# A change to a kernel

A Trainium2 kernel in raw Bass. Each change is traced through the code before it is run; then its result is given, and at the end why.

## The inputs

From the reference program:

~~~python
kernel_name = 'mk_gnn_preln_d4_gnn_r8_6bb0fb'
~~~

The reference program's inputs, by name, type and shape:

~~~text
x: float32 [256, 768]
src: int32 [8192]
dst: int32 [8192]
edge_type_3: int32 [8192]
L0_gnn_query_embs: float32 [8, 64, 768]
L0_gnn_W_rel1: float32 [3, 768, 768]
L0_gnn_W_root1: float32 [768, 768]
L0_gnn_b1: float32 [768]
L0_gnn_W_rel2: float32 [3, 768, 768]
L0_gnn_W_root2: float32 [768, 768]
L0_gnn_b2: float32 [768]
L0_gnn_Wg: float32 [768, 1536]
L0_gnn_bg: float32 [768]
L0_gnn_Wq: float32 [768, 1536]
L0_gnn_bq: float32 [768]
L1_gnn_W1: float32 [768, 768]
L1_gnn_a_src1: float32 [8, 96]
L1_gnn_a_dst1: float32 [8, 96]
L1_gnn_b1: float32 [768]
L1_gnn_W2: float32 [768, 768]
L1_gnn_a_src2: float32 [1, 768]
L1_gnn_a_dst2: float32 [1, 768]
L1_gnn_b2: float32 [768]
L2_gnn_W1: float32 [768, 2048]
L2_gnn_att_src1: float32 [4, 512]
L2_gnn_att_dst1: float32 [4, 512]
L2_gnn_b1: float32 [2048]
L2_gnn_W2: float32 [2048, 768]
L2_gnn_att_src2: float32 [1, 768]
L2_gnn_att_dst2: float32 [1, 768]
L2_gnn_b2: float32 [768]
L3_gnn_W: float32 [768, 768]
L3_gnn_b: float32 [768]
~~~

## The kernel

This version passes the check below. Parts that the changes do not touch are left out, as marked.

~~~python
from contextlib import ExitStack
import concourse.bass as bass
from concourse import mybir
F32 = mybir.dt.float32
F32R = mybir.dt.float32r
BF16 = mybir.dt.bfloat16
FP16 = mybir.dt.float16
I32 = mybir.dt.int32
ALU = mybir.AluOpType
ACT = mybir.ActivationFunctionType
AX = mybir.AxisListType
P = 128
N = 256
NT = N // P
D = 768
KT = D // P
R = 3
E = 8192
ET = E // P
B = 8
NB = N // B
# ... lines 22 to 24 left out
EPS_SM = 1e-16
NO_EDGE = -1e30
SLOPE = 0.2
BLK = 6 * 256
H1, C1 = 8, 96
H2, C2W = 4, 512
CT2 = H2 * C2W // P
# ... lines 32 to 38 left out
ROOT = (12, 33)
# ... lines 40 to 57 stand in the diff
CPB = 2 * KT
GC = 4
# ... lines 60 to 68 stand in the diff
        def alloc(stack, name, shape, dt=F32):
            return stack.enter_context(nc.sbuf_tensor(name, shape, dt))
# ... lines 71 to 75 left out
        cnt = alloc(ctx, "cnt", [P, NT, N])
        cntS = alloc(ctx, "cntS", [P, NT, N], F32R)
        mask = alloc(ctx, "mask", [P, 2, NT, N])
        bcol = alloc(ctx, "bcol", [P, 48 + NB])
# ... lines 80 to 86 left out
        identity = eye[:, 0, 0:P]
        eyeR = alloc(ctx, "eyeR", [P, P], F32R)
        warm = alloc(ctx, "warm", [P, 2])
# ... lines 90 to 103 left out
        first = l0.enter_context(ExitStack())
# ... lines 105 to 135 left out
        gl = ctx.enter_context(ExitStack())
        x = alloc(gl, "x", [P, NT, D])
# ... lines 138 to 143 stand in the diff
        alp = alloc(gl, "alp", [P, 2, NT, 24])
        al = alloc(gl, "al", [P, 2, NT, 8])
        mx = alloc(gl, "mx", [P, NT, 8])
        xs = alloc(gl, "xs", [P, NT, 8])
        ms = alloc(gl, "ms", [P, NT, 8])
        bb = alloc(gl, "bb", [P, NT, 16])
        zsel = alloc(gl, "zsel", [P, N], F32R)
# ... lines 151 to 156 stand in the diff
        zr = alloc(gl, "zr", [P, NT])
        ys = gl.enter_context(ExitStack())
        arow1 = alloc(ys, "arow1", [P, 2, H2 * C2W])
# ... lines 160 to 162 left out
        ptH = alloc(ys, "ptH", [P, PS_, NT, N], F32R)
        ptL = alloc(ys, "ptL", [P, PS_, NT, N], F32R)
# ... lines 165 to 167 left out
        tmp = alloc(zs, "tmp", [P, 4, 256])
        arow2 = alloc(zs, "arow2", [P, 2, D])
# ... lines 170 to 173 left out
        ps = ctx.enter_context(nc.psum_tensor("ps", [P, 8, 512], F32))
        def banks(a, n):
            return ps[:, a:a + n, :].rearrange("p a b -> p (a b)")
        def f(ap):
            return ap.bitcast(F32)
        sems = {}
        for name in """warm_ready ld_x ld_eye ld_const ld_sel ld_edge ld_q ld_bcol w_hi w_lo w_used chain achain pchain
                ln_var ln_std ln_h lnT lnH lnL edges_ready oh_ready src_ready oh_used counts_mm cr_ready cnt_ready
                eyeR_ready zsel_step zsel_ready zero_step ones_ready colsum_mm cntT_mm mask_ready deg_ready sdeg cn_ready qT_ready qg_hi qg_lo
                rel_hi rel_lo root_mm root_sum root_h h2_ready hg_hi hg_lo sel_ready lhs_q lhs_c0 lhs_c1 lhs_c2 lhs_in lhs_in1 z_ready sig_ready mul_ready fold_ready red_done acc_copied qi_mm
# ... lines 184 to 190 stand in the diff
            return sems[name]
# ... lines 192 to 197 left out
        def root_bank(ot):
# ... lines 199 to 206 stand in the diff
            pe.matmul(dst, a[0], b[0], start=start, stop=False, **kw)
            pe.matmul(dst, a[0], b[1], start=False, stop=False, **kw)
            return pe.matmul(dst, a[1], b[0], start=False, stop=stop, **kw)
        def wblock(i, k, w, p=P):
            s = i % SPL
            return tuple(t[0:p, s, 0:k * w].rearrange("p (k w) -> p k w", k=k) for t in (wH, wL))
        block = ctx.enter_context(nc.Block())
        @block.sync
        def _(sp):
            sp.dma_start(edge_i[:], ins["edges"].rearrange("k p t -> p k t")).then_inc(S("ld_edge"), 16)
# ... lines 217 to 264 left out
        def _(pe):
            def w_wait(i):
                pe.wait_ge(S("w_lo"), i + 1)
# ... lines 268 to 278 left out
            def keep_warm(n, bank):
                for _ in range(n):
                    pe.matmul(ps[:, bank, :], ones[:], cntS[:, :, :].rearrange("p t n -> p (t n)"),
                              start=True, stop=True)
            def natural(i, bank, a, fresh=None):
                w_wait(i)
# ... lines 285 to 288 left out
                for n, (t, kt) in enumerate(pairs):
                    if fresh and n % 4 == 0:
                        pe.wait_ge(S(fresh[0]), fresh[1] + n // 4 + 1)
                    m = mm3(pe, ps[:, bank, t * 256:(t + 1) * 256],
# ... lines 293 to 318 stand in the diff
                    pe.wait_ge(S("src_ready"), by_act)
# ... lines 320 to 489 left out
            def row(dst, pair_, k):
                one = eyeR[:, k:k + 1].broadcast_to([P, P])
                pe.matmul(dst, one, pair_[0], start=True, stop=False)
                return pe.matmul(dst, one, pair_[1], start=False, stop=True)
            def attention_T(a, heads, gs, zg, cw, nct, done, order):
                heads0, steps0, pairs0, inv0 = done
                keep_warm(W_AL, 5)
                pe.wait_ge(S("al_ready"), a + 1)
                for t in range(NT):
# ... lines 499 to 505 stand in the diff
                    if h % 2:
# ... lines 507 to 513 stand in the diff
                    m.then_inc(S("bT_mm"), 1)
# ... lines 515 to 518 left out
                def sums(h):
                    q = h // zg
                    pe.wait_ge(S("pt_lo"), nh[0] + h + 1)
# ... lines 522 to 551 left out
                for step in order.split():
# ... lines 553 to 557 left out
                    else:
                        {"s": sums, "o": outputs, "z": rzrow}[step[0]](k)
# ... lines 560 to 614 stand in the diff
                natural(GCN + j, j, hT[1], None if j else ("lnL", 9))
# ... lines 616 to 625 left out
        def _(act):
# ... lines 627 to 635 left out
            def table(func):
                act.activation(warm[:, 1:2], warm[:, 0:1], func).then_inc(S("achain"), 1)
                tables[0] += 1
                act.wait_ge(S("achain"), tables[0])
# ... lines 640 to 688 left out
            for g in range(2):
# ... lines 690 to 736 left out
                for j in range(3):
# ... lines 738 to 743 left out
                    if g == 0:
                        act.wait_ge(S("blend_ready"), j + 1)
                        act.copy(hT[0][0][:, 2 * j:2 * j + 2, :], ps[:, 2 * j:2 * j + 2, 0:N]).then_inc(S("hn_hi"), 1)
                    split_hi(WQ[g] + 3 + j + 3)
            nh = [0]
            def tile_hi(src, cols):
                act.copy(hH[:, :, cols:cols + 256], src).then_inc(S("gh_hi"), 1)
            def tiles_natural(i0, n):
                for j in range(n):
# ... lines 753 to 770 stand in the diff
                    act.wait_ge(S("pt_lo"), nh[0] + h - ES + 1)
                act.copy(e[:, h % ES, 1, :], ps[:, bank, N:2 * N]).then_inc(S("row_copied"), 1)
            def exps(h):
                act.wait_ge(S("arg_ready"), nh[0] + h + 1)
                s = h % ES
                for st in range(NT):
                    m = act.activation(e[:, s, st, :], e[:, s, st, :], ACT.Exp, bias=als2[:, st, h:h + 1])
                m.then_inc(S("exps_ready"), 1)
# ... lines 779 to 783 left out
            def attention_T(heads, both, cw, b0, done, i0, order):
# ... lines 785 to 802 left out
                for step in order.split():
                    k = int(step[1])
                    if step[0] == "c":
                        pt_high(k, heads0 + k - PS_ + 1 if k >= PS_ else None)
# ... lines 807 to 838 stand in the diff
            ln(2)
            act.wait_ge(S("lay_half"), 2)
# ... lines 841 to 851 stand in the diff
            load_bias(ins["brow3"])
            ln_relu(3)
            for j in range(3):
                act.wait_ge(S("w_used"), GCN + j + 1)
# ... lines 856 to 858 left out
                m.then_inc(S("gh_hi"), 1)
        @block.gpsimd
        def _(pool):
            def split_lo(i):
                if i >= NBLK:
                    return
                pool.wait_ge(S("w_hi"), i + 1)
                pool.tensor_tensor(wL[:, i % SPL, :], wraw[:, i % RAW, :], f(wH[:, i % SPL, :]), ALU.subtract)\
                    .then_inc(S("w_lo"), 1)
# ... lines 868 to 896 left out
            def attention_T(k0, cw, steps0, i0, order):
                for step in order.split():
# ... lines 899 to 903 left out
                    else:
                        gt_low(k, cw, steps0)
            for i in range(HG[1] + 5, G1A + 3):
                split_lo(i)
            pool.wait_ge(S("x_ready"), 2)
            pool.memset(f(gTH[:, 2:4, :]), 0.0).then_inc(S("zero_step"), 1)
            pool.wait_ge(S("zero_step"), 1)
            zeros = f(gTH[:, 2:4, :])
            for pair_ in (bT, aT, rzT):
                for w in pair_:
                    m = pool.tensor_copy(w[:], zeros if pair_ is bT else zeros[:, 0, :])
            m.then_inc(S("zero_step"), 1)
# ... lines 916 to 929 stand in the diff
        def _(dve):
            steps = [0]
            def link(ins_):
                steps[0] += 1
                ins_.then_inc(S("chain"), 1)
                dve.wait_ge(S("chain"), steps[0])
# ... lines 936 to 952 left out
            def split(dst, src, hi_sem=None, lo_sem=None):
                link(dve.tensor_copy(dst[0], src))
                return dve.tensor_tensor(dst[1], src, f(dst[0]), ALU.subtract)
# ... lines 956 to 1126 left out
            def tile_al(q, cols, arow, per):
                j = cols // 256
                dve.wait_ge(S("gh_hi"), tiles[0] + 1)
                tiles[0] += 1
                for v in range(2):
                    m = dve.tensor_tensor(tmp[:, 2 * v:2 * v + 2, :], q,
                                          arow[:, v, cols:cols + 256].unsqueeze(1).broadcast_to([P, NT, 256]), ALU.mult)
# ... lines 1134 to 1139 stand in the diff
            def tiles_of(n, src, arow, per, *rest):
                for j in range(n):
                    tile_al(src(j), j * 256, arow, per)
# ... lines 1143 to 1162 stand in the diff
                if h % 2 == 0:
                    rows[0] += 1
                    dve.wait_ge(S("als_rows"), rows[0])
                row = ps[:, h // 2, (h % 2) * N:(h % 2 + 1) * N] if heads > 1 else ps[:, 0, 0:N]
# ... lines 1167 to 1182 left out
            def exponents(h, bank):
                k, s = nh[0] + h, h % ES
                dve.wait_ge(S("row_copied"), k + 1)
                for st in range(NT):
                    m = dve.scalar_tensor_tensor(e[:, s, st, :], ps[:, bank, 0:N], als8[:, st, h:h + 1],
                                                 e[:, s, 1, :], ALU.add, ALU.max)
                m.then_inc(S("arg_ready"), 1)
            def weights_of(h, c):
                s = h % ES
                dve.wait_ge(S("exps_ready"), nh[0] + h + 1)
                dve.scalar_tensor_tensor(e[:, s, :, :], e[:, s, :, :], 1.0, c, ALU.min, ALU.mult)\
                   .then_inc(S("pt_ready"), 1)
# ... lines 1195 to 1201 stand in the diff
                    dve.wait_ge(S("zT_mm"), inv0 + q + 1)
# ... lines 1203 to 1206 left out
                    split(tuple(w[0:heads, :] for w in rzT), z32[0:heads, :]).then_inc(S("rzT_ready"), 1)
# ... lines 1208 to 1223 left out
                def elu(p):
                    s = p % SU
                    dve.wait_ge(S("act_u"), steps0 + p + 1)
                    uu, rr = u[0:cw, s, :, :], ru[0:cw, s, :, :]
                    link(dve.tensor_scalar(uu, uu, 1.0, -1.0, ALU.min, ALU.add))
                    link(dve.tensor_tensor(rr, rr, uu, ALU.add))
                    dve.tensor_copy(gTH[0:cw, 2 * p:2 * p + 2, :], rr).then_inc(S("elu_ready"), 1)
                for step in order.split():
                    k = int(step[1])
                    {"x": lambda k: maxima(k, heads, msk), "B": lambda k: terms(k, gs), "T": split_terms,
# ... lines 1234 to 1251 stand in the diff
                scale, b0 = (zr, 0) if scale_z else (dinv, 4)
# ... lines 1253 to 1267 left out
            ln_lo(1)
# ... lines 1269 to 1295 stand in the diff
            ln_lo(3)
            for j in range(3):
                dve.wait_ge(S("gh_hi"), tiles[0] + 1)
# ... lines 1299 to 1305 left out
def kernel(x, src, dst, edge_type_3, L0_gnn_query_embs, L0_gnn_W_rel1, L0_gnn_W_root1, L0_gnn_b1, L0_gnn_W_rel2,
# ... lines 1307 to 1313 left out
    def blocks(w):
# ... lines 1315 to 1338 stand in the diff
    node = np.tile(eye32, (1, 32))
    token = np.repeat(eye32, NB, axis=1)
    arrays = {
        "x": a(x),
        "edges": np.stack([a(src), a(dst), a(edge_type_3)]).reshape(3, P, ET),
        "iota": np.tile(np.arange(R * N, dtype=np.float16), (P, 1)),
        "eye": np.eye(N, dtype=np.float32).reshape(NT, P, N).transpose(1, 0, 2),
        "sel": np.concatenate([node, node, token, token]),
# ... lines 1347 to 1353 stand in the diff
        "brow1": a(L1_gnn_b2), "brow2": a(L2_gnn_b2), "brow3": a(L3_gnn_b),
# ... lines 1355 to 1357 left out
    ins = {k: nc.dram_tensor(f"in_{k}", v.shape, mybir.dt.from_np(v.dtype), kind="ExternalInput").ap()
           for k, v in arrays.items()}
# ... lines 1360 to 1363 left out
~~~

## The check

Each version is built for the chip and then run in the instruction-level simulator with its race detector on. The run must end, and the outputs must be finite and agree with the reference within bounds. A version can fail by a data race, a semaphore race, a deadlock, NaN or inf, wrong values, a read of memory that it has not written, or a refusal by the build. The simulator fills memory that was never written with NaN and refuses most reads of bytes that still belong to an earlier tile. The race detector takes semaphore waits and drains, with what follows from them, as order. Queue order serves between TensorE's matmuls and transposes, except in the row-tile case below; on another engine it does not order a compute instruction's write after an earlier compute instruction's read, whatever the distance. It also counts as data races, when nothing orders them, two engines on one PSUM bank and 32-partition quadrant, reads included; two matmuls from different row tiles of one tiling mode into one bank and quadrant; and two Pool instructions in which different Q7 cores both read or both write the same 16 partitions, the cores being counted from each operand's start partition. A wait on an engine's compute instruction covers its earlier compute instructions. Most reads of SBUF or PSUM bytes last written under another tensor's name are refused, padding included.

## Change 1, to the kernel above

~~~diff
--- before.py
+++ after.py
@@ -40,18 +40,18 @@
 HG = (15, 36)
 WQ = (18, 39)
 G1A, G1B = 45, 48
-G2A, G2B = 52, 60
-GCN = 68
-NBLK = 71
-BYCOL = 5
+G2A, G2B = 51, 59
+GCN = 67
+NBLK = 70
+BY1, BY2 = 3, 5
 UPB = 6
+HW = C1 + 2
 ES = 3
-W_LN, W_AL, W_ALT, W_B, W_BT, W_F, W_AL1, W_B1, W_PT, W_U = 18, 13, 4, (4, 9), (6, 6), 4, 13, 8, 16, 4
+W_LN, W_AL, W_ALT, W_B, W_BT, W_F, W_AL1, W_PT, W_U = 18, 13, 4, (4, 9), (6, 6), 4, 10, 20, 4
 LAGR = 2
 ZR = 3
 PR = 4
 FR = 3
-ngroups = (0, 2, 3, 5)
 PS_ = 3
 SU = 4
 CH = NB * 32
@@ -60,9 +60,12 @@
 UNF = (CPB - 1,)
 FOLDS = [k for k in range(CPB) if k not in UNF]
 NF = len(FOLDS)
-def unit_order(k):
-    return ([(kt, cb) for kt in range(k - BYCOL) for cb in range(3)] +
-            [(kt, cb) for cb in range(3) for kt in range(k - BYCOL, k)])
+def unit_order(k, bycol):
+    return ([(kt, cb) for kt in range(k - bycol) for cb in range(3)] +
+            [(kt, cb) for cb in range(3) for kt in range(k - bycol, k)])
+def column_end(k, bycol, cb):
+    n = unit_order(k, bycol).index((k - 1, cb))
+    return divmod(n, UPB)
 def build(nc, ins, out):
     ctx = ExitStack()
     with ctx:
@@ -138,6 +141,14 @@
         brow = alloc(gl, "brow", [P, D])
         gTH = alloc(gl, "gTH", [P, CT2, N], F32R)
         gTL = alloc(gl, "gTL", [P, CT2, N], F32R)
+        wide = gl.enter_context(ExitStack())
+        hN = alloc(wide, "hN", [P, NT, H1 * HW])
+        pT = alloc(wide, "pT", [P, 2, NT, N])
+        r02 = alloc(wide, "r02", [P, 4, 2, N])
+        uN = alloc(wide, "uN", [P, NT, D])
+        xe = alloc(wide, "xe", [P, NT, 384])
+        b1row = alloc(wide, "b1row", [P, D])
+        wide.close()
         hH = alloc(gl, "hH", [P, NT, H2 * C2W], F32R)
         hL = alloc(gl, "hL", [P, NT, H2 * C2W], F32R)
         hT.append((alloc(gl, "hTH1", [P, KT, N], F32R), alloc(gl, "hTL1", [P, KT, N], F32R)))
@@ -151,6 +162,10 @@
         aT = tuple(alloc(gl, f"aT{q}", [P, N], F32R) for q in "HL")
         bT = tuple(alloc(gl, f"bT{q}", [P, 2, N], F32R) for q in "HL")
         rzT = tuple(alloc(gl, f"rzT{q}", [P, N], F32R) for q in "HL")
+        ald02 = alloc(gl, "ald02", [P, NT, 8])
+        ald08 = alloc(gl, "ald08", [P, NT, 8])
+        c2 = alloc(gl, "c2", [P, NT, 8])
+        rzN = alloc(gl, "rzN", [P, NT, 8])
         als2 = alloc(gl, "als2", [P, NT, 8])
         als8 = alloc(gl, "als8", [P, NT, 8])
         z32 = alloc(gl, "z32", [8, N])
@@ -184,7 +199,8 @@
                 qi_ready qi_hi qi_lo blend_ready row_copied arg_ready th_ready alpha_ready hn_ready hn_hi hn_lo hnT x_res x_ready arow1_in arow2_in brow_in xb_ready
                 col_done gh_hi gh_free gh_lo al_ready alT_mm alT_ready als_rows b_ready bT_mm bT_ready brow_mm exps_ready
                 pt_ready pt_hi pt_lo out_mm out_half zT_mm rzT_ready rz_mm rz_ready u_ready act_u elu_ready gt_ready fin_mm lay_half
-                stored""".split():
+                al_mul rows_mm r02_ready lr_ready mx_step c2_ready ex_ready pT_mm pT_ready outn_mm uN_ready xe_ready eluN_ready gT_mm gT_hi gT_lo
+                b1row_in stored""".split():
             sems[name] = ctx.enter_context(nc.semaphore(name))
         w_in = [ctx.enter_context(nc.semaphore(f"w_in{s}")) for s in range(RAW)]
         def S(name):
@@ -199,8 +215,12 @@
             return 2 * (ot % 4)
         def hn_bank(t):
             return 6 if t == 0 else 0
-        def ubank(cb):
-            return 4 + cb
+        def ubank(layer, cb):
+            return (2 if layer == 1 else 4) + cb
+        def row_bank(p):
+            return (3, 0, 1, 2)[p]
+        def outn_bank(h, dt):
+            return (6 if h < 4 else 0) + dt
         def src_natural(bank):
             return ps[:, bank, :].rearrange("p (t w) -> p t w", t=NT)
         def mm3(pe, dst, a, b, start, stop, **kw):
@@ -293,26 +313,36 @@
                             tuple(h[:, kt, t * P:(t + 1) * P] for h in a), tuple(q[:, kt, :] for q in wb),
                             n == 0 or (kt == 0 and not fresh), kt == KT - 1, skip_group_check=bool(fresh))
                 m.then_inc(S("w_used"), 1)
-            def natural_units(i0, k, kp, steps0, pairs):
+            def unit(i0, n, layer, k, bycol):
+                kt, cb = unit_order(k, bycol)[n]
+                if n % UPB == 0:
+                    w_wait(i0 + n // UPB)
+                wb = wblock(i0 + n // UPB, UPB, 256)
+                for t in range(NT):
+                    m = mm3(pe, ps[:, ubank(layer, cb), t * 256:(t + 1) * 256],
+                            tuple(h[:, kt, t * P:(t + 1) * P] for h in (gTH, gTL)),
+                            tuple(q[:, n % UPB, :] for q in wb), kt == 0 and t == 0, kt == k - 1, skip_group_check=True)
+                if n % UPB == UPB - 1:
+                    m.then_inc(S("w_used"), 1)
+                elif kt == k - 1:
+                    m.then_inc(S("col_done"), 1)
+            def units_1():
+                pe.wait_ge(S("pT_ready"), H1)
+                for n, (kt, cb) in enumerate(unit_order(KT, BY1)):
+                    if n == 7:
+                        elu_transposes(1)
+                    if n in (0, 6, 9, 11):
+                        pe.wait_ge(S("gT_lo"), (0, 6, 9, 11).index(n) + 1)
+                    unit(G1B, n, 1, KT, BY1)
+            def units_2():
                 keep_warm(W_U, 4)
+                pe.wait_ge(S("rz_ready"), H2 // 2)
                 seen = 0
-                pe.wait_ge(S("rz_ready"), pairs)
-                for n, (kt, cb) in enumerate(unit_order(k)):
-                    i = i0 + n // UPB
-                    if n % UPB == 0:
-                        w_wait(i)
+                for n, (kt, cb) in enumerate(unit_order(CT2, BY2)):
                     if kt // 2 >= seen:
-                        pe.wait_ge(S("gt_ready"), steps0 + kt // 2 + 1)
+                        pe.wait_ge(S("gt_ready"), kt // 2 + 1)
                         seen = kt // 2 + 1
-                    wb = wblock(i, UPB, 256, kp)
-                    for t in range(NT):
-                        m = mm3(pe, ps[:, ubank(cb), t * 256:(t + 1) * 256],
-                                tuple(h[0:kp, kt, t * P:(t + 1) * P] for h in (gTH, gTL)),
-                                tuple(q[:, n % UPB, :] for q in wb), kt == 0 and t == 0, kt == k - 1, skip_group_check=True)
-                    if n % UPB == UPB - 1:
-                        m.then_inc(S("w_used"), 1)
-                    elif kt == k - 1:
-                        m.then_inc(S("col_done"), 1)
+                    unit(G2B, n, 3, CT2, BY2)
             def count_tile(t, k, start, stop, by_act=None):
                 pe.wait_ge(S("oh_ready"), t + 1)
                 if by_act is not None:
@@ -499,7 +529,7 @@
                     m = pe.transpose(ps[0:heads, 6, t * P:(t + 1) * P], al[:, 0, t, 0:heads], identity)
                 m.then_inc(S("alT_mm"), 1)
                 keep_warm(W_ALT, 5)
-                pe.wait_ge(S("alT_ready"), a // 2 + 1)
+                pe.wait_ge(S("alT_ready"), 1)
                 pe.wait_ge(S("eyeR_ready"), 1)
                 for h in range(heads):
                     m = row(ps[:, h // 2, (h % 2) * N:(h % 2 + 1) * N], tuple(q[:] for q in aT), h)
@@ -507,7 +537,7 @@
                         m.then_inc(S("als_rows"), 1)
                 for q in range(2):
                     keep_warm(W_B[q], 5 + 2 * q)
-                    pe.wait_ge(S("b_ready"), ngroups[a] + q + 1)
+                    pe.wait_ge(S("b_ready"), q + 1)
                     for t in range(NT):
                         dst = ps[0:2 * gs, 6 + q, (1 - q) * N + t * P:(1 - q) * N + (t + 1) * P]
                         m = pe.transpose(dst, bb[:, t, 2 * gs * q:2 * gs * (q + 1)], identity)
@@ -560,55 +590,91 @@
                 nh[0] += heads
             def drows(a, h, gs):
                 q = h // gs
-                pe.wait_ge(S("bT_ready"), 2 * (a // 2) + q + 1)
+                pe.wait_ge(S("bT_ready"), q + 1)
                 if h >= 2:
                     pe.wait_ge(S("arg_ready"), nh[0] + h - 1)
                 for v in range(2):
                     m = row(ps[:, 4 + h % 2, v * N:(v + 1) * N], tuple(w[:, q, :] for w in bT), v * gs + h % gs)
                 m.then_inc(S("brow_mm"), 1)
+            def score_rows(h, bank, half):
+                for t in range(NT):
+                    m = pe.matmul(ps[:, bank, half * N + t * P:half * N + (t + 1) * P],
+                                  al[:, 0, t, h:h + 1].broadcast_to([P, P]), identity, start=True, stop=True)
+                return m
+            def exp_transposes(n, slot, bank):
+                pe.wait_ge(S("ex_ready"), n + 1)
+                for st in range(NT):
+                    for dt in range(NT):
+                        m = pe.transpose(ps[:, bank, st * N + dt * P:st * N + (dt + 1) * P],
+                                         e[:, slot, dt, st * P:(st + 1) * P], identity)
+                m.then_inc(S("pT_mm"), 1)
+            def elu_transposes(q):
+                for t in range(NT):
+                    pe.wait_ge(S("eluN_ready"), 2 * q + t + 1)
+                    for j in range(3):
+                        kt = 3 * q + j
+                        bank = outn_bank(4 * q, 0) + j // 2
+                        m = pe.transpose(ps[:, bank, j % 2 * N + t * P:j % 2 * N + (t + 1) * P],
+                                         uN[:, t, kt * P:(kt + 1) * P], identity)
+                        if t == 1 and j:
+                            m.then_inc(S("gT_mm"), 1)
+            def attention_N(order):
+                def rows(p):
+                    if p:
+                        pe.wait_ge(S("gh_hi"), p)
+                    for k in range(2):
+                        m = score_rows(2 * p + k, row_bank(p), k)
+                    m.then_inc(S("rows_mm"), 1)
+                def trans(h):
+                    if h >= 2:
+                        pe.wait_ge(S("pT_ready"), h - 1)
+                    exp_transposes(h, h % ES, 4 + h % 2)
+                def outputs(h):
+                    pe.wait_ge(S("pT_ready"), h + 1)
+                    if h == 4:
+                        pe.wait_ge(S("lr_ready"), 6)
+                    for dt in range(NT):
+                        dst = ps[:, outn_bank(h, dt), h % 4 * HW:h % 4 * HW + HW]
+                        for st in range(NT):
+                            m = pe.matmul(dst, pT[:, h % 2, st, dt * P:(dt + 1) * P],
+                                          hN[:, st, h * HW:(h + 1) * HW], start=st == 0, stop=st == NT - 1)
+                    m.then_inc(S("outn_mm"), 1)
+                keep_warm(W_AL1, 6)
+                pe.wait_ge(S("al_ready"), 1)
+                for step in order.split():
+                    {"r": rows, "t": trans, "o": outputs, "g": elu_transposes}[step[0]](int(step[1]))
             def attention_1(a):
+                n = H1 + a // 2
                 keep_warm(W_AL1, 7)
                 pe.wait_ge(S("al_ready"), a + 1)
-                for t in range(NT):
-                    m = pe.matmul(ps[:, 0, t * P:(t + 1) * P], al[:, 0, t, 0:1].broadcast_to([P, P]), identity,
-                                  start=True, stop=True)
-                m.then_inc(S("als_rows"), 1)
-                keep_warm(W_B1, 7)
-                pe.wait_ge(S("b_ready"), ngroups[a] + 1)
-                for v in range(2):
-                    for t in range(NT):
-                        m = pe.matmul(ps[:, 7, v * N + t * P:v * N + (t + 1) * P],
-                                      bb[:, t, v:v + 1].broadcast_to([P, P]), identity, start=True, stop=True)
-                m.then_inc(S("brow_mm"), 1)
-                keep_warm(W_PT, 5)
-                pe.wait_ge(S("pt_lo"), nh[0] + 1)
+                score_rows(0, 0, 0).then_inc(S("rows_mm"), 1)
+                keep_warm(W_PT, 7)
+                exp_transposes(n, 0, 7)
+                pe.wait_ge(S("gh_hi"), (6, 17)[a // 2])
                 for dt in range(NT):
                     for fc in range(2):
                         w = 384 + 2 * fc
                         for st in range(NT):
-                            q = ptH[:, 0, st, dt * P:(dt + 1) * P], ptL[:, 0, st, dt * P:(dt + 1) * P]
-                            m = mm3(pe, ps[:, 2 * dt + fc, 0:w], q,
-                                    (hH[:, st, fc * 384:fc * 384 + w], hL[:, st, fc * 384:fc * 384 + w]),
-                                    st == 0, st == NT - 1)
+                            if dt == 0 and fc == 0:
+                                pe.wait_ge(S("pT_ready"), H1 + 2 * (a // 2) + st + 1)
+                            m = pe.matmul(ps[:, 2 * dt + fc, 0:w], pT[:, 0, st, dt * P:(dt + 1) * P],
+                                          hN[:, st, fc * 384:fc * 384 + w], start=st == 0, stop=st == NT - 1)
                     m.then_inc(S("fin_mm"), 1)
-                nh[0] += 1
             transposes(1)
             for j in range(3):
                 natural(G1A + j, j, hT[1], None if j else ("lnL", 3))
-            pe.wait_ge(S("zsel_ready"), 1)
-            attention_T(0, H1, 4, H1, C1, 1, (0, 0, 0, 0),
-                        "d2 f0 d3 f0 f0 s0 o0 f1 d4 s1 o1 f2 d5 s2 o2 f3 d6 s3 o3 d7 s4 o4 s5 o5 s6 o6 s7 o7 "
-                        "f4 f4 f4 z0 z1 f4 z2 f4 f4 z3 f4 f4")
-            natural_units(G1B, H1, C1, 0, H1 // 2)
+            attention_N("r0 r1 r2 r3 t0 t1 o0 t2 o1 t3 o2 t4 o3 t5 o4 t6 o5 g0 t7 o6 o7")
+            units_1()
             attention_1(1)
             transposes(2)
             for j in range(8):
                 if j >= 4:
-                    pe.wait_ge(S("gh_free"), 6 + j - 3)
+                    pe.wait_ge(S("gh_free"), j - 3)
                 natural(G2A + j, j % 4, hT[1], None if j else ("lnL", 6))
-            attention_T(2, H2, 2, 2, P, 4, (H1, H1 // 2, H1 // 2, 1),
+            pe.wait_ge(S("zsel_ready"), 1)
+            attention_T(2, H2, 2, 2, P, 4, (0, 0, 0, 0),
                         "d2 f0 d3 f0 s0 f0 s1 o0 z0 s2 o1 s3 o2 z1 o3")
-            natural_units(G2B, CT2, P, H1 // 2, (H1 + H2) // 2)
+            units_2()
             attention_1(3)
             transposes(3)
             for j in range(3):
@@ -753,18 +819,26 @@
                     act.wait_ge(S("w_used"), i0 + j + 1)
                     tile_hi(ps[:, j % 4, :].rearrange("p (t w) -> p t w", t=NT), j * 256)
                     split_hi(i0 + j + 3)
-            def tiles_units(i0, k, cols_done):
-                nblk = 3 * k // UPB
-                ends = [n // UPB for n, (kt, cb) in enumerate(unit_order(k)) if kt == k - 1]
-                for j in range(nblk):
-                    for cb in range(3):
-                        if ends[cb] == j and cb < 2:
-                            act.wait_ge(S("col_done"), cols_done + cb + 1)
-                            tile_hi(src_natural(ubank(cb)), cb * 256)
+            def store_tile(n, bank, j):
+                act.wait_ge(S("al_mul"), n + 1)
+                act.copy(hN[:, :, j * 256:(j + 1) * 256], src_natural(bank)).then_inc(S("gh_hi"), 1)
+            def tiles_heads(i0):
+                for j in range(3):
                     act.wait_ge(S("w_used"), i0 + j + 1)
-                    if j == nblk - 1:
-                        tile_hi(src_natural(ubank(2)), 512)
                     split_hi(i0 + j + 3)
+                    act.wait_ge(S("al_mul"), j + 1)
+                    heads = hN[:, :, :].rearrange("p t (h w) -> p t h w", w=HW)
+                    act.copy(heads[:, :, :, 32 * j:32 * j + 32],
+                             src_natural(j).rearrange("p t (h w) -> p t h w", w=32)).then_inc(S("gh_hi"), 1)
+            def tiles_units(i0, layer, k, bycol, first):
+                ends = [column_end(k, bycol, cb)[0] for cb in range(3)]
+                for j in range(3 * k // UPB):
+                    for cb in range(2):
+                        if ends[cb] == j:
+                            store_tile(first + cb, ubank(layer, cb), cb)
+                    act.wait_ge(S("w_used"), i0 + j + 1)
+                    split_hi(i0 + j + 3)
+                store_tile(first + 2, ubank(layer, 2), 2)
             def row_copy(h, bank):
                 act.wait_ge(S("brow_mm"), nh[0] + h + 1)
                 if h >= ES:
@@ -807,32 +881,59 @@
                     else:
                         {"r": lambda h: row_copy(h, 4 + h % 2), "W": lambda j: split_hi(i0 + j), "e": exps, "z": rz_copy, "b": branches}[step[0]](k)
                 nh[0] += heads
-            def attention_1():
+            def small_rows(n, slot, bank, w):
+                act.wait_ge(S("rows_mm"), n + 1)
+                act.activation(r02[:, slot, :, :].rearrange("p k n -> p (k n)")[:, 0:w], ps[:, bank, 0:w], ACT.Copy,
+                               scale=SLOPE).then_inc(S("r02_ready"), 1)
+            def exps_N(n, slot, h, c2_count):
+                act.wait_ge(S("lr_ready"), n + 1)
+                act.wait_ge(S("c2_ready"), c2_count)
+                for dt in range(NT):
+                    m = act.activation(e[:, slot, dt, :], e[:, slot, dt, :], ACT.Exp, bias=c2[:, dt, h:h + 1])
+                m.then_inc(S("ex_ready"), 1)
+            def attention_N(order):
+                def elu_exp(q):
+                    for dt in range(NT):
+                        act.wait_ge(S("uN_ready"), (1, 3)[q])
+                        if q:
+                            act.wait_ge(S("eluN_ready"), dt + 1)
+                        act.activation(xe[:, dt, :], uN[:, dt, q * 384:(q + 1) * 384], ACT.Exp).then_inc(S("xe_ready"), 1)
+                def elu_hi(i):
+                    kt, w = ((0, 2), (2, 1), (3, 2), (5, 1))[i]
+                    act.wait_ge(S("gT_mm"), i + 1)
+                    act.copy(gTH[:, kt:kt + w, :].rearrange("p k n -> p (k n)"),
+                             ps[:, outn_bank(4 * (i // 2), 0) + i % 2, 0:w * N]).then_inc(S("gT_hi"), 1)
                 table(ACT.Exp)
-                row_copy(0, 7)
-                exps(0)
-                nh[0] += 1
+                for step in order.split():
+                    {"r": lambda p: small_rows(p, p, row_bank(p), 2 * N),
+                     "x": lambda h: exps_N(h, h % ES, h, 1 if h < 2 else 2),
+                     "y": elu_exp, "h": elu_hi}[step[0]](int(step[1]))
+            def attention_1(a):
+                table(ACT.Exp)
+                k = a // 2
+                small_rows(4 + k, 0, 0, N)
+                exps_N(H1 + k, 0, 0, 3 + k)
             def load_att1(att):
                 n = att.shape[1]
                 act.dma_start(arow1[:, :, 0:n], att.partition_broadcast(P)).then_inc(S("arow1_in"), 16)
             def load_att2(att, steps_done):
-                act.wait_ge(S("gt_ready"), steps_done)
+                if steps_done:
+                    act.wait_ge(S("gt_ready"), steps_done)
                 act.dma_start(arow2[:], att.partition_broadcast(P)).then_inc(S("arow2_in"), 16)
             def load_bias(bias):
                 act.dma_start(brow[:], bias.partition_broadcast(P)).then_inc(S("brow_in"), 16)
             table(ACT.Sqrt)
             act.wait_ge(S("x_ready"), 2)
             load_att1(ins["att11"])
+            load_att2(ins["att12"], 0)
+            act.dma_start(b1row[:], ins["b1row"].partition_broadcast(P)).then_inc(S("b1row_in"), 16)
             load_bias(ins["brow1"])
             ln(1)
             ln_relu(1)
-            tiles_natural(G1A, 3)
-            attention_T(H1, True, C1, 24, (0, 0, 0, 0), G1B,
-                        "r0 r1 e0 r2 e1 c0 r3 c1 e2 e3 r4 c2 e4 r5 c3 e5 r6 c4 e6 r7 c5 e7 c6 c7 "
-                        "z0 z1 z2 b0 z3 b1 b2 b3 W3")
-            load_att2(ins["att12"], H1 // 2)
-            tiles_units(G1B, H1, 0)
-            attention_1()
+            tiles_heads(G1A)
+            attention_N("r0 r1 r2 r3 x0 x1 x2 x3 x4 x5 y0 x6 x7 h0 h1 y1 h2 h3")
+            tiles_units(G1B, 1, KT, BY1, 3)
+            attention_1(1)
             table(ACT.Sqrt)
             act.wait_ge(S("fin_mm"), 2)
             load_att1(ins["att21"])
@@ -841,11 +942,11 @@
             load_bias(ins["brow2"])
             ln_relu(2)
             tiles_natural(G2A, 8)
-            attention_T(H2, False, P, 32, (H1, H1 // 2, H1 // 2, 1), G2B,
+            attention_T(H2, False, P, 32, (0, 0, 0, 0), G2B,
                         "r0 r1 e0 r2 e1 c0 c1 r3 e2 c2 e3 c3 z0 b0 b1 b2 b3 z1 b4 b5 W3 b6 b7 W4 W5")
-            load_att2(ins["att22"], H1 // 2 + CT2 // 2)
-            tiles_units(G2B, CT2, 2)
-            attention_1()
+            load_att2(ins["att22"], CT2 // 2)
+            tiles_units(G2B, 3, CT2, BY2, 6)
+            attention_1(3)
             table(ACT.Sqrt)
             ln(3)
             act.wait_ge(S("lay_half"), 4)
@@ -916,14 +1017,9 @@
             pool.tensor_copy(zsel[:], zeros[:, 0, :]).then_inc(S("zsel_step"), 1)
             pool.wait_ge(S("zsel_step"), 1)
             pool.tensor_copy(zsel[:, P:P + 1], warm[:, 0:1]).then_inc(S("zsel_ready"), 1)
-            for i in range(G1A + 3, G1A + 6):
+            for i in range(G1A + 3, G2B + 3):
                 split_lo(i)
-            attention_T(0, C1, 0, G1B, "p0 p1 p2 p3 p4 p5 p6 p7 g0 g1 g2 g3")
-            for i in range(G1A + 6, G2A + 3):
-                split_lo(i)
-            for i in range(G2A + 3, G2B + 3):
-                split_lo(i)
-            attention_T(H1 + 1, P, H1 // 2, G2B, "p0 p1 p2 p3 g0 g1 g2 g3 W3 g4 g5 W4 g6 g7 W5")
+            attention_T(0, P, 0, G2B, "p0 p1 p2 p3 g0 g1 g2 g3 W3 g4 g5 W4 g6 g7 W5")
             for i in range(G2B + 6, NBLK):
                 split_lo(i)
         @block.vector
@@ -1134,6 +1230,109 @@
                 link(m)
                 link(dve.tensor_reduce(alp[:, :, :, per * j:per * (j + 1)].rearrange("p v t a -> p (v t) a"),
                                        tmp[:, :, :].rearrange("p v (a c) -> p v a c", a=per), AX.X, ALU.add))
+            def tiles_heads(i0):
+                for j in range(3):
+                    dve.wait_ge(S("w_used"), i0 + j + 1)
+                    cs = slice(j * 256, (j + 1) * 256)
+                    for v in range(2):
+                        m = dve.tensor_tensor(tmp[:, 2 * v:2 * v + 2, :], src_natural(j),
+                                              arow1[:, v, cs].unsqueeze(1).broadcast_to([P, NT, 256]), ALU.mult)
+                    m.then_inc(S("al_mul"), 1)
+                    tiles[0] += 1
+                    dve.wait_ge(S("al_mul"), tiles[0])
+                    link(dve.tensor_reduce(alp[:, :, :, 8 * j:8 * (j + 1)].rearrange("p v t a -> p (v t) a"),
+                                           tmp[:, :, :].rearrange("p v (a c) -> p v a c", a=8), AX.X, ALU.add))
+                dve.tensor_reduce(al[:, :, :, :].rearrange("p v t h -> p (v t) h"),
+                                  alp[:, :, :, :].rearrange("p v t (k h) -> p (v t) h k", k=3),
+                                  AX.X, ALU.add).then_inc(S("al_ready"), 1)
+            def tiles_units(a, i0, layer, k, bycol, cols_done):
+                for cb in range(3):
+                    blk, pos = column_end(k, bycol, cb)
+                    if pos == UPB - 1:
+                        dve.wait_ge(S("w_used"), i0 + blk + 1)
+                    else:
+                        cols_done += 1
+                        dve.wait_ge(S("col_done"), cols_done)
+                    cs = slice(cb * 256, (cb + 1) * 256)
+                    if cb:
+                        dve.wait_ge(S("al_mul"), (3, 6)[a // 2] + cb)
+                    for v in range(2):
+                        for t in range(NT):
+                            m = dve.tensor_tensor_reduce(tmp[:, 2 * v + t, :], ps[:, ubank(layer, cb), t * 256:(t + 1) * 256],
+                                                         arow2[:, v, cs], 1.0, 0.0, ALU.mult, ALU.add,
+                                                         alp[:, v, t, cb:cb + 1])
+                    m.then_inc(S("al_mul"), 1)
+                    tiles[0] += 1
+                dve.wait_ge(S("al_mul"), (3, 6)[a // 2] + 3)
+                dve.tensor_reduce(al[:, :, :, 0:1].rearrange("p v t h -> p (v t) h"),
+                                  alp[:, :, :, 0:3].rearrange("p v t (h k) -> p (v t) h k", k=3),
+                                  AX.X, ALU.add).then_inc(S("al_ready"), 1)
+            def target_terms(a, heads):
+                dve.wait_ge(S("al_ready"), a + 1)
+                dve.tensor_scalar(ald08[:, :, 0:heads], al[:, 1, :, 0:heads], 1.0 - SLOPE, None, ALU.mult)
+                link(dve.tensor_scalar(ald02[:, :, 0:heads], al[:, 1, :, 0:heads], SLOPE, None, ALU.mult))
+            mxs = [0]
+            def maxima_N(h, n, row, msk):
+                dve.wait_ge(S("r02_ready"), n + 1)
+                if mxs[0] >= 2:
+                    dve.wait_ge(S("mx_step"), mxs[0] - 1)
+                for dt in range(NT):
+                    m = dve.tensor_tensor_reduce(tmp[:, mxs[0] % 2 * 2 + dt, :], row, mask[:, msk, dt, :], 1.0, -3.0e38,
+                                                 ALU.add, ALU.max, mx[:, dt, h:h + 1])
+                m.then_inc(S("mx_step"), 1)
+                mxs[0] += 1
+            def terms_N(h0, h1):
+                dve.wait_ge(S("mx_step"), mxs[0])
+                hs_ = slice(h0, h1)
+                link(dve.tensor_tensor(xs[:, :, hs_], mx[:, :, hs_], al[:, 1, :, hs_], ALU.add))
+                link(dve.scalar_tensor_tensor(ms[:, :, hs_], xs[:, :, hs_], SLOPE, xs[:, :, hs_], ALU.mult, ALU.max))
+                dve.tensor_tensor(c2[:, :, hs_], ald02[:, :, hs_], ms[:, :, hs_], ALU.subtract).then_inc(S("c2_ready"), 1)
+            def lrelu_N(h, slot, n, row, small):
+                for dt in range(NT):
+                    m = dve.scalar_tensor_tensor(e[:, slot, dt, :], row, ald08[:, dt, h:h + 1], small, ALU.add, ALU.max)
+                m.then_inc(S("lr_ready"), 1)
+            def attention_N(order):
+                def row(h):
+                    return ps[:, row_bank(h // 2), h % 2 * N:(h % 2 + 1) * N]
+                def lrelu(h):
+                    if h >= ES:
+                        dve.wait_ge(S("pT_mm"), h - ES + 1)
+                    lrelu_N(h, h % ES, h // 2, row(h), r02[:, h // 2, h % 2, :])
+                def evict(h):
+                    dve.wait_ge(S("pT_mm"), h + 1)
+                    if h >= 2:
+                        dve.wait_ge(S("outn_mm"), h - 1)
+                    dve.scalar_tensor_tensor(pT[:, h % 2, :, :].rearrange("p s n -> p (s n)"), ps[:, 4 + h % 2, :], 1.0,
+                                             cnt[:, :, :].rearrange("p s n -> p (s n)"),
+                                             ALU.min, ALU.mult).then_inc(S("pT_ready"), 1)
+                def normalise(i):
+                    h0, h1 = ((0, 4), (4, 7), (7, 8))[i]
+                    dve.wait_ge(S("outn_mm"), h1)
+                    b = outn_bank(h0, 0)
+                    k0, k1 = h0 % 4, (h1 - 1) % 4 + 1
+                    z = ps[:, b:b + 2, 0:4 * HW].rearrange("p b (h w) -> p b h w", w=HW)[:, :, k0:k1, C1]
+                    link(dve.tensor_scalar(rzN[:, :, h0:h1], z, EPS_SM, None, ALU.add))
+                    link(dve.reciprocal(rzN[:, :, h0:h1], rzN[:, :, h0:h1]))
+                    for dt in range(NT):
+                        for h in range(h0, h1):
+                            m = dve.scalar_tensor_tensor(uN[:, dt, h * C1:(h + 1) * C1], ps[:, b + dt, h % 4 * HW:h % 4 * HW + C1],
+                                                         rzN[:, dt, h:h + 1], b1row[:, h * C1:(h + 1) * C1], ALU.mult, ALU.add)
+                    m.then_inc(S("uN_ready"), 1)
+                def elu(q):
+                    for dt in range(NT):
+                        dve.wait_ge(S("xe_ready"), 2 * q + dt + 1)
+                        uu = uN[:, dt, q * 384:(q + 1) * 384]
+                        link(dve.tensor_scalar(xe[:, dt, :], xe[:, dt, :], 1.0, -1.0, ALU.min, ALU.add))
+                        dve.tensor_tensor(uu, uu, xe[:, dt, :], ALU.max).then_inc(S("eluN_ready"), 1)
+                def elu_lo(i):
+                    kt, w = ((0, 2), (2, 1), (3, 2), (5, 1))[i]
+                    dve.wait_ge(S("gT_hi"), i + 1)
+                    dve.tensor_tensor(gTL[:, kt:kt + w, :].rearrange("p k n -> p (k n)"),
+                                      ps[:, outn_bank(4 * (i // 2), 0) + i % 2, 0:w * N],
+                                      f(gTH[:, kt:kt + w, :]).rearrange("p k n -> p (k n)"), ALU.subtract).then_inc(S("gT_lo"), 1)
+                for step in order.split():
+                    {"M": lambda h: maxima_N(h, h // 2, row(h), 0), "C": lambda q: terms_N((0, 2)[q], (2, 8)[q]),
+                     "L": lrelu, "V": evict, "N": normalise, "E": elu, "K": elu_lo}[step[0]](int(step[1]))
             def tile_lo(q, cols):
                 dve.tensor_tensor(hL[:, :, cols:cols + 256], q, f(hH[:, :, cols:cols + 256]), ALU.subtract)\
                    .then_inc(S("gh_free"), 1)
@@ -1143,20 +1342,14 @@
                     if j < n - 1:
                         tile_lo(src(j), j * 256)
                 begin(*rest, lambda: tile_lo(src(n - 1), (n - 1) * 256))
-            def src_units(j):
-                return src_natural(ubank(j))
-            def ones_column():
-                dve.tensor_copy(hH[:, :, D:D + 2], warm[:, 0:1].unsqueeze(1).broadcast_to([P, NT, 2]))
-                dve.memset(f(hL[:, :, D:D + 2]), 0.0)
             def begin(a, heads, nparts, last_low):
                 dve.tensor_reduce(al[:, :, :, 0:heads].rearrange("p v t h -> p (v t) h"),
                                   alp[:, :, :, 0:heads * nparts].rearrange("p v t (h k) -> p (v t) h k", k=nparts),
                                   AX.X, ALU.add).then_inc(S("al_ready"), 1)
                 last_low()
                 dve.wait_ge(S("al_ready"), a + 1)
-                if heads > 1:
-                    dve.wait_ge(S("alT_mm"), a // 2 + 1)
-                    split(tuple(q[0:heads, :] for q in aT), ps[0:heads, 6, 0:N]).then_inc(S("alT_ready"), 1)
+                dve.wait_ge(S("alT_mm"), 1)
+                split(tuple(q[0:heads, :] for q in aT), ps[0:heads, 6, 0:N]).then_inc(S("alT_ready"), 1)
                 dve.tensor_scalar(als2[:, :, 0:heads], al[:, 0, :, 0:heads], SLOPE, None, ALU.mult)
                 link(dve.tensor_scalar(als8[:, :, 0:heads], al[:, 0, :, 0:heads], 1.0 - SLOPE, None, ALU.mult))
             def maxima(h, heads, msk):
@@ -1195,7 +1388,7 @@
             def attention_T(a, heads, gs, zg, cw, nct, msk, c, done, order):
                 heads0, steps0, pairs0, inv0 = done
                 def split_terms(q):
-                    dve.wait_ge(S("bT_mm"), 2 * (a // 2) + q + 1)
+                    dve.wait_ge(S("bT_mm"), q + 1)
                     split(tuple(w[0:2 * gs, q, :] for w in bT), ps[0:2 * gs, 6 + q, (1 - q) * N:(2 - q) * N])\
                         .then_inc(S("bT_ready"), 1)
                 def inverse(q):
@@ -1234,18 +1427,19 @@
                      "m": lambda k: exponents(k, 4 + k % 2), "w": lambda k: weights_of(k, c),
                      "i": inverse, "n": normalise, "g": elu}[step[0]](k)
                 nh[0] += heads
-            def attention_1(msk, c):
-                maxima(0, 1, msk)
-                terms(0, 1)
-                exponents(0, 7)
-                weights_of(0, c)
-                k = nh[0]
-                dve.wait_ge(S("pt_ready"), k + 1)
-                dve.tensor_copy(ptH[:, 0, :, :], e[:, 0, :, :]).then_inc(S("pt_hi"), 1)
-                dve.wait_ge(S("pt_hi"), k + 1)
-                dve.tensor_tensor(ptL[:, 0, :, :], e[:, 0, :, :], f(ptH[:, 0, :, :]), ALU.subtract)\
-                   .then_inc(S("pt_lo"), 1)
-                nh[0] += 1
+            def attention_1(a, msk, c):
+                k = a // 2
+                row = ps[:, 0, 0:N]
+                target_terms(a, 1)
+                maxima_N(0, 4 + k, row, msk)
+                lrelu_N(0, 0, 4 + k, row, r02[:, 0, 0, :])
+                terms_N(0, 1)
+                dve.wait_ge(S("pT_mm"), H1 + k + 1)
+                for st in range(NT):
+                    dve.scalar_tensor_tensor(pT[:, 0, st, :], ps[:, 7, st * N:(st + 1) * N], 1.0, c[:, st, :],
+                                             ALU.min, ALU.mult).then_inc(S("pT_ready"), 1)
+            def ones_column():
+                dve.memset(hN[:, :, D:D + 2], 1.0)
             def finish(k, scale_z):
                 dve.wait_ge(S("brow_in"), 16 * (k + 1))
                 link(dve.tensor_tensor(x[:], x[:], brow[:].unsqueeze(1).broadcast_to([P, NT, D]), ALU.add))
@@ -1269,27 +1463,29 @@
             dve.wait_ge(S("arow1_in"), 16)
             dve.wait_ge(S("mask_ready"), 2)
             dve.wait_ge(S("zero_step"), 2)
-            tiles_of(3, src_natural, arow1, 8, 0, H1, 3)
-            attention_T(0, H1, 4, H1, C1, 1, 0, cnt[:], (0, 0, 0, 0),
-                        "x0 x1 x2 x3 B0 x4 x5 T0 x6 m0 m1 x7 B1 w0 w1 m2 T1 m3 w2 m4 w3 m5 w4 m6 w5 m7 w6 w7 "
-                        "i0 n0 n1 g0 n2 g1 n3 g2 g3")
+            dve.wait_ge(S("b1row_in"), 16)
+            dve.memset(hN[:, :, :].rearrange("p t (h w) -> p t h w", w=HW)[:, :, :, C1:HW], 1.0)
+            tiles_heads(G1A)
+            target_terms(0, H1)
+            attention_N("M0 M1 C0 L0 L1 M2 M3 M4 M5 M6 M7 C1 V0 L2 V1 L3 V2 L4 V3 L5 V4 N0 L6 V5 E0 L7 V6 V7 "
+                        "K0 N1 K1 N2 E1 K2 K3")
             ones_column()
             dve.wait_ge(S("arow2_in"), 16)
-            tiles_of(3, src_units, arow2, 1, 1, 1, 3)
-            attention_1(0, cnt[:])
+            tiles_units(1, G1B, 1, KT, BY1, 0)
+            attention_1(1, 0, cnt)
             finish(0, True)
             for t in range(NT):
                 ln_norm(2, t, x, hnat1)
             ln_lo(2)
             dve.wait_ge(S("arow1_in"), 32)
             tiles_of(8, lambda j: src_natural(j % 4), arow1, 1, 2, H2, 2)
-            attention_T(2, H2, 2, 2, P, 4, 1, f(cntS[:]), (H1, H1 // 2, H1 // 2, 1),
+            attention_T(2, H2, 2, 2, P, 4, 1, f(cntS[:]), (0, 0, 0, 0),
                         "x0 x1 B0 x2 x3 T0 B1 m0 m1 T1 w0 w1 m2 m3 w2 i0 w3 n0 n1 n2 n3 i1 g0 g1 n4 n5 g2 g3 "
                         "n6 n7 g4 g5 g6 g7")
             ones_column()
             dve.wait_ge(S("arow2_in"), 32)
-            tiles_of(3, src_units, arow2, 1, 3, 1, 3)
-            attention_1(1, f(cntS[:]))
+            tiles_units(3, G2B, 3, CT2, BY2, 1)
+            attention_1(3, 1, f(cntS))
             finish(1, True)
             for t in range(NT):
                 ln_norm(3, t, x, hnat1)
@@ -1315,24 +1511,24 @@
         w = a(w)
         m = w.shape[1] // 256
         return w.reshape(KT, P, m, 256).transpose(2, 1, 0, 3).reshape(m, P, BLK)
-    def units(w, rows):
+    def units(w, bycol):
         w = a(w)
-        k = w.shape[0] // rows
-        v = w.reshape(k, rows, 3, 256)
-        v = np.stack([v[kt, :, cb] for kt, cb in unit_order(k)]).reshape(3 * k // UPB, UPB, rows, 256)
-        full = np.zeros((v.shape[0], P, BLK), v.dtype)
-        full[:, :rows] = v.transpose(0, 2, 1, 3).reshape(v.shape[0], rows, BLK)
-        return full
+        k = w.shape[0] // P
+        v = w.reshape(k, P, 3, 256)
+        v = np.stack([v[kt, :, cb] for kt, cb in unit_order(k, bycol)]).reshape(3 * k // UPB, UPB, P, 256)
+        return v.transpose(0, 2, 1, 3).reshape(v.shape[0], P, BLK)
+    def by_thirds(w):
+        w = a(w)
+        return w.reshape(-1, H1, 3, C1 // 3).transpose(0, 2, 1, 3).reshape(w.shape)
     wg, wq = a(L0_gnn_Wg).T, a(L0_gnn_Wq).T
     stream = [blocks(wg[D:])]
     for w_rel, w_root in ((L0_gnn_W_rel1, L0_gnn_W_root1), (L0_gnn_W_rel2, L0_gnn_W_root2)):
         stream += [blocks(w) for w in a(w_rel)] + [blocks(w_root), blocks(wg[:D]),
                                                    blocks(wq[:D]), blocks(wq[D:])]
-    stream += [blocks(L1_gnn_W1), units(L1_gnn_W2, C1), blocks(L2_gnn_W1), units(L2_gnn_W2, P), blocks(L3_gnn_W)]
+    stream += [blocks(by_thirds(L1_gnn_W1)), units(L1_gnn_W2, BY1), blocks(L2_gnn_W1), units(L2_gnn_W2, BY2), blocks(L3_gnn_W)]
     bcol = np.zeros((P, 48 + NB), np.float32)
     for c0, b in ((0, L0_gnn_b1), (6, L0_gnn_b2), (12, L0_gnn_bg), (18, L0_gnn_bq)):
         bcol[:, c0:c0 + KT] = a(b).reshape(KT, P).T
-    bcol[:C1, 24:32] = a(L1_gnn_b1).reshape(H1, C1).T
     bcol[:, 32:48] = a(L2_gnn_b1).reshape(CT2, P).T
     bcol[:, 48:] = np.tile(np.eye(NB, dtype=np.float32), (P // NB, 1))
     eye32 = np.eye(32, dtype=np.float32)
@@ -1347,7 +1543,7 @@
         "qT": a(L0_gnn_query_embs).reshape(B * LQ, KT, P).transpose(2, 1, 0),
         "bcol": bcol,
         "weights": np.concatenate(stream),
-        "att11": np.stack([a(L1_gnn_a_src1).reshape(-1), a(L1_gnn_a_dst1).reshape(-1)]),
+        "att11": by_thirds(np.stack([a(L1_gnn_a_src1).reshape(-1), a(L1_gnn_a_dst1).reshape(-1)])), "b1row": a(L1_gnn_b1),
         "att12": np.stack([a(L1_gnn_a_src2).reshape(-1), a(L1_gnn_a_dst2).reshape(-1)]),
         "att21": np.stack([a(L2_gnn_att_src1).reshape(-1), a(L2_gnn_att_dst1).reshape(-1)]),
         "att22": np.stack([a(L2_gnn_att_src2).reshape(-1), a(L2_gnn_att_dst2).reshape(-1)]),
~~~

### Trace

1. The diff in its order.
 - Constants: one block fewer in layer-1 second weights (G1B=48..50, G2A=51, G2B=59, GCN=67, NBLK=70); BY1, BY2, HW=98.
 - `unit_order` and `column_end` take `bycol`.
 - A `wide` stack holds hN, pT, r02, uN, xe, b1row and is closed before hH and hL.
 - Small tiles ald02, ald08, c2, rzN; new semaphores.
 - Bank helpers: `ubank`, `row_bank`=(3,0,1,2), `outn_bank`=(6 or 0)+dt.
 - PE: `unit`, `units_1`, `units_2`, `attention_N`, a new `attention_1`.
 - ACT: `store_tile`, `tiles_heads`, `small_rows`, `exps_N`, `attention_N`, early arow2 and b1row loads.
 - Pool: layer-1 attention removed, splits merged.
 - DVE: `tiles_heads`, `tiles_units`, `maxima_N`, `terms_N`, `lrelu_N`, `attention_N`, a new `attention_1`.
 - Host: `by_thirds`, `units` packing, b1row.

2. Space of `wide`: hN 6272, pT 4096, r02 8192, uN 6144, xe 3072, b1row 3072, in all 30848 B. hH plus hL are 2 x 16384 = 32768 B, so the overlay adds nothing. The four small tiles add 256 B. Does layer 2 disturb the overlay? hN data and its ones column are rewritten under hN before `attention_1(3)`, and pT and r02 inside it, before they are read. b1row and uN serve layer 1 alone. This holds.

3. Could arow2 be loaded too early? `load_att2(..., 0)` drops the gt_ready wait. The allocations near arow2 are partly left out. Layer 1 no longer runs the old u/ru ELU path, and the att22 load keeps `gt_ready` 8. Nothing printed shows a clash.

4. Score tiles. DVE reads bank j, incs al_mul; ACT waits al_mul j+1, copies 8x32 columns to hN, incs gh_hi. PE `rows(p)` for p=1,2,3 goes to banks 0,1,2 after gh_hi 1,2,3. Bank 3 for p=0 was not a `natural` target. The host's thirds order gives block j the 32 channels of every head, matching `32 * j:32 * j + 32` and the `(k h)` reduce with k=3. Closed.

5. Cycle check. DVE: M0 M1 C0 L0 L1 M2..M7 C1 V0. V0 needs pT_mm 1, from t0, which needs ex_ready 1, which needs lr_ready 1 and c2_ready 1, both earlier. V2 needs outn_mm 1. N0 needs outn_mm 4 (o3, pT_ready 4). ACT y0 stands after x5 and needs uN_ready 1; V5 needs t5 and x5, both ahead of y0. g0 needs eluN_ready 2, given by E0 before L7. t7 follows g0, x7 follows y0, V7 then has pT_mm 8. y1 needs uN_ready 3, that is N0, N1, N2; K1's gT_hi 2 comes from h1, ahead of y1. No cycle.

6. Slots. e has three: L3 waits pT_mm 1, L7 waits pT_mm 5. pT has two: V2 waits outn_mm 1, V7 waits outn_mm 6. Transpose banks 4 and 5: t2 waits pT_ready 1, t7 waits pT_ready 6. xe is overwritten for q=1 only after eluN_ready 1 and 2. All ordered.

7. Output banks. Heads 0..3 write banks 6 and 7, heads 4..7 banks 0 and 1, each at `h % 4 * HW`. o4 waits lr_ready 6, so rows of heads 2..5 in banks 0 and 1 are finished with; heads 6 and 7 are in bank 2. N0 waits outn_mm 4 and reads banks 6 and 7, while PE goes on to o4 in banks 0 and 1. N0 is disjoint from them, and g0 writes banks 6 and 7 only after eluN_ready, behind N0.

8. Does the same hold for N1? `h0, h1 = ((0, 4), (4, 7), (7, 8))[i]` gives 4, 7 for i=1, and the wait is `dve.wait_ge(S("outn_mm"), h1)`, value 7. Each `outputs(h)` increments once at its last matmul, so 7 is the end of o6. N1 then reads z from `ps[:, 0:2, ...]` at columns 96, 194, 292 and the head data, in banks 0 and 1 over all 128 partitions.

9. What does PE do then? Its order ends `o5 g0 t7 o6 o7`. o7 waits only pT_ready 8, from V7. DVE's order is `V6 V7 K0 N1 K1 N2`, so V7 is ahead of N1. o7's destination is `ps[:, outn_bank(7, dt), 294:392]`, banks 0 and 1. Once o6 completes, outn_mm is 7, N1 is released, and o7 runs straight on the PE queue.

10. Is another edge ordering them? K0 waits gT_hi 1, from h0, from gT_mm 1 in g0, which precedes t7, o6 and o7. V7's wait is pT_mm 8, from t7, also before o7. Nothing makes N1 wait for outn_mm 8, and o7 waits for nothing that follows N1. The columns are disjoint, but the Trainium skill's PSUM page states that a TensorE write and a VectorE read in one bank and quadrant collide even at disjoint columns. The detector counts that pair.

11. Remaining places. N2 waits outn_mm 8. `units_1` uses banks 2, 3 and 4 after pT_ready 8, when L7 and V6 have read theirs. Its second ELU transposes, into banks 0 and 1, wait eluN_ready 3, behind N2. K0 and K1 follow the ACT copy of their bank. gh_hi totals 3+3 before layer 2, matching `(6, 17)` with 8 and 3 more. In `attention_1`, the pT wait per st precedes the first use, and ACT's r02 read of bank 0 precedes DVE's. No stronger fault appears.

12. Weighing: space, counts and waits otherwise close. The pair N1 (DVE reads of banks 0 and 1) against o7 (PE writes of the same banks) has no order on any schedule, and it is met in the first attention, before any output exists. The forecast is a data race of the PSUM bank kind.

Verdict before the run: it fails with a data race (chance of passing: 6 in 100).

### Result

The version failed with a data race.

~~~text
RaceCondition: Single-core race (core 0)
WRITE(gTH) without proper synchronization with prior op READ(gTH) which is Pool instruction #234, but this WRITE is only synchronized with Pool instructions through #233.
Prior Instruction I-7064 :  PL TensorCopy out=[dt.float32r@zsel_set:[[256, 128], [1, 256]]] in=[dt.float32@gTH_set+512:[[4096, 128], [1, 256]]]  update:S[zsel_step]++1
Current Instruction I-6521 : ACT TensorCopy wait:S[gT_mm]>=2 out=[dt.float32r@gTH_set+512:[[4096, 128], [1, 256]]] in=[dt.float32@ps_set+3584:[[4096, 128], [1, 256]]]  update:S[gT_hi]++1
~~~

## Trying a fix

The message: the prior read is Pool #234, I-7064, the copy from `zeros[:, 0, :]` (`gTH` at +512, tile 2) into `zsel`. The current write is ACT I-6521, `elu_hi(1)` into that tile after `gT_mm` 2. It is ordered only through #233, which `zero_step` 2 covers. The copy follows that increment. Change 1 moved PE's `zsel_ready` wait from before layer 1's attention to before layer 2's, so `gT_mm` does not carry the copy. The wait must precede `gT_mm`; before `attention_N` on PE is its old place and covers both `elu_hi(1)` and `elu_hi(2)`. The fault of steps 9 and 10 is separate: `normalise(1)` reads banks 0 and 1 at `outn_mm` 7, unordered with `o7`. It must wait for 8.

~~~diff
--- before.py
+++ after.py
@@ -664,4 +664,5 @@
             for j in range(3):
                 natural(G1A + j, j, hT[1], None if j else ("lnL", 3))
+            pe.wait_ge(S("zsel_ready"), 1)
             attention_N("r0 r1 r2 r3 t0 t1 o0 t2 o1 t3 o2 t4 o3 t5 o4 t6 o5 g0 t7 o6 o7")
             units_1()
@@ -1308,5 +1309,5 @@
                 def normalise(i):
                     h0, h1 = ((0, 4), (4, 7), (7, 8))[i]
-                    dve.wait_ge(S("outn_mm"), h1)
+                    dve.wait_ge(S("outn_mm"), (4, 8, 8)[i])
                     b = outn_bank(h0, 0)
                     k0, k1 = h0 % 4, (h1 - 1) % 4 + 1
~~~

`zsel_ready` 1 comes after the copy's `zsel_step` wait, so PE's transposes and `gT_mm` carry the read to ACT. Pool needs nothing from layer 1's attention to reach it. `normalise(1)` now follows `o7`, whose `pT_ready` 8 comes from V7, ahead of N1, so no cycle arises. No count or space changes. The remaining risk is a third fault, likely in the overlay or a left-out line, that the early stop hid. Chance of passing: 80 in 100.

The patched version passed the check.

The run confirms both hunks together, in the simulator and not on a chip; neither was tested alone, and no message named N1 against `o7`. The patch cures the reported race. "covers both" is loose: `elu_hi(2)` writes tiles 3 and 4, which the zsel copy does not read. Neither "must" holds: ACT could wait on `zsel_ready` itself, or head 7 could take bank 5. Given up: N1's overlap with `o7`.

## Why change 1 failed

The deciding rule, that a wait on a compute instruction covers it and the earlier compute instructions of its engine, comes from the check. The Trainium skill's architecture page calls unsynchronised access to the same memory a real hazard. Before the change, PE's wait stood ahead of the work that layer 1's `gTH` writes followed. On a chip, a Pool copy that ran after `elu_hi(1)` would put ELU values into zsel; nothing but timing puts the copy first, and no chip run was made to look for harm.

The trace in hindsight. The outcome was right by another cause: the trace never looked at Pool's zero source. Steps 8 to 10 decided it, with DVE's N1 against PE's o7 in banks 0 and 1. Their counts hold against the code, but the message does not report that pair. In the patched version N1 waits for `outn_mm` 8, the end of o7; no run tested that pair alone.

Step 11, "No stronger fault appears", is false: the race that the message reports lies in `elu_hi(1)`.

Step 12, "space, counts and waits otherwise close", is false: the `zsel_ready` wait had moved to layer 2.

Step 1 leaves that moved wait out. Step 3 rests on left-out lines; the patched version keeps the early arow2 load, and the check found no clash there.

To carry over. When a change moves a semaphore wait later, list every read and write on the signalling engine that the wait covered, a borrowed zero source included. Check each conflicting access to those bytes on another engine, new or old, that no longer follows the wait, for some other wait that orders it.
